# A change to a kernel

A Trainium2 kernel in raw Bass. Each change is traced through the code before it is run; then its result is given, and at the end why.

## The inputs

From the reference program:

~~~python
kernel_name = 'mk_decoder_preln_d2_seqx_r8_f08f6e'
~~~

The reference program's inputs, by name, type and shape:

~~~text
x: float32 [8, 128, 128]
ctx_768: float32 [8, 77, 96]
L0_attn_Wq: float32 [128, 1024]
L0_attn_Wkv: float32 [128, 2048]
L0_attn_Wo: float32 [1024, 128]
L0_attn_bo: float32 [128]
L0_attn_rel_emb: float32 [32, 16]
L0_xattn_Wq: float32 [128, 128]
L0_xattn_bq: float32 [128]
L0_xattn_Wk: float32 [96, 128]
L0_xattn_bk: float32 [128]
L0_xattn_Wv: float32 [96, 128]
L0_xattn_bv: float32 [128]
L0_xattn_Wo: float32 [128, 128]
L0_xattn_bo: float32 [128]
L0_ffn_gate_w: float32 [16, 128]
L0_ffn_expert_bias: float32 [16]
L0_ffn_w_gate: float32 [16, 128, 128]
L0_ffn_w_up: float32 [16, 128, 128]
L0_ffn_w_down: float32 [16, 128, 128]
L0_ffn_shared_gate_w: float32 [128, 128]
L0_ffn_shared_up_w: float32 [128, 128]
L0_ffn_shared_down_w: float32 [128, 128]
L1_attn_Wqkv: float32 [128, 384]
L1_attn_bqkv: float32 [384]
L1_attn_Wout: float32 [128, 128]
L1_attn_bout: float32 [128]
L1_attn_gamma: float32 [128]
L1_attn_beta: float32 [128]
L1_attn_W1: float32 [128, 512]
L1_attn_b1: float32 [512]
L1_attn_W2: float32 [512, 128]
L1_attn_b2: float32 [128]
L1_xattn_Wq: float32 [128, 128]
L1_xattn_bq: float32 [128]
L1_xattn_Wk: float32 [96, 128]
L1_xattn_bk: float32 [128]
L1_xattn_Wv: float32 [96, 128]
L1_xattn_bv: float32 [128]
L1_xattn_Wo: float32 [128, 128]
L1_xattn_bo: float32 [128]
L1_ffn_Wg: float32 [128, 8]
L1_ffn_W1: float32 [8, 128, 512]
L1_ffn_b1: float32 [8, 512]
L1_ffn_W2: float32 [8, 512, 128]
L1_ffn_b2: float32 [8, 128]
~~~

## The kernel

This version passes the check below. Parts that the changes do not touch are left out, as marked.

~~~python
from contextlib import ExitStack
import numpy as np
import concourse.bass as bass
from concourse import mybir
F32 = mybir.dt.float32
BF16 = mybir.dt.bfloat16
F32R = mybir.dt.float32r
ALU = mybir.AluOpType
ACT = mybir.ActivationFunctionType
AX = mybir.AxisListType.X
P = 128
B = 8
T = B * P
PAIRS = B // 2
PT2 = 2 * P
H = 16
DH0 = 64
DH = P // H
NKV = 77
CKV = 96
# ... lines 21 to 30 left out
NG = 4
HG = 4
VW = DH + 1
CLASSES = [(0, 2, 1, 0), (2, 4, 2, 256), (6, 4, 4, 512), (10, 4, 8, 640), (14, 2, 16, 704)]
KEYCOLS = sum(P // s for s in STRIDES)
BLOCKS = [(0, 128, 0, 1), (128, 128, 1, 1), (256, 128, 2, 2), (384, 128, 4, 2), (512, 128, 6, 4), (640, 80, 10, 6)]
def free(ap, dims):
    return bass.AP(tensor=ap.tensor, offset=ap.offset, ap=[list(ap.ap[0])] + [list(d) for d in dims])
def shape_constants():
    head = np.arange(P) // DH
    head_of = (head[:, None] == np.arange(H)[None, :]).astype(np.float32)
    own = np.zeros((P, H), np.float32)
    for _, rows, h0, nh in BLOCKS:
        at = 0
# ... lines 45 to 61 left out
    earlier = (np.arange(P)[:, None] < np.arange(P)[None, :]).astype(np.float32)
# ... lines 63 to 66 left out
def keep_busy(pe, bank, tables, count):
    pick, ident_bf = tables[:2]
    for _ in range(count):
        pe.matmul(bank[:, 0:4 * P], ident_bf[0:CKV, :], pick[:, 0:4, :], start=True, stop=True)
def program(nc, a, out, scratch, spread0):
    ctx = ExitStack()
    def tools(stack, tag):
        def sb(name, shape, dt=F32):
            return stack.enter_context(nc.sbuf_tensor(f"{tag}{name}", shape, dt))
# ... lines 76 to 80 left out
    sb, _, gsem = tools(ctx, "")
    x_all = sb("x_all", [P, B, P])
    xn_all = sb("xn_all", [P, B, P])
    xnT_all = sb("xnT_all", [P, T])
    consts = sb("consts", [P, 2 * P + 2 * H + E1 + HG])
    ident = consts[:, 0:P]
    earlier_f = consts[:, P:2 * P]
    head_of = consts[:, 2 * P:2 * P + H]
    own = consts[:, 2 * P + H:2 * P + 2 * H]
# ... lines 90 to 101 left out
    earlier = sb("earlier", [P, P], BF16)
# ... lines 103 to 111 left out
    tables = (pick, ident_bf, earlier, ones, gate_w, ebias, wg, b2, x_done, routing)
# ... lines 113 to 117 left out
    stats_done, mv_done, rstd_done, normed, turn_done, copied = (
# ... lines 119 to 122 left out
    HB = B // 2
# ... lines 124 to 175 left out
    def attention0():
        SC = float(DH0) ** -0.5
        GROUPS = 4 * B
        BLOCK = 4
        TURN, PV, DOWN, ADD, NORM = 2, 3, 4, 5, 6
# ... lines 181 to 205 left out
        def v_unit(g):
            return next(out_of(k)[1] for k, (what, j, of) in enumerate(fills)
                        if what == "v" and of == g // BLOCK and j == (g % BLOCK) // 2)
        def place(g):
            block, bb = divmod(g, BLOCK)
            half, hg = divmod(block, NG)
            return block, half, hg, bb
        with ExitStack() as st:
# ... lines 214 to 229 left out
            pT = [sb(f"pT{j}", [P, HG, P]) for j in range(2)]
# ... lines 231 to 238 left out
            sbk = ps("score", (P, 2, 512))
            tb = [ps(f"turn{j}", (P, HG, P)) for j in range(2)]
            pvf = ps("pv")
            pvb = pvf[:, 0:2 * P].rearrange("p (c q) -> p c q", c=2)
# ... lines 243 to 259 left out
            def scores():
                return sbk[:, :, 0:2 * P]
            def pairs(t):
                return t[:, :, :].rearrange("p (r c) k -> p r (c k)", r=2)
            @block.sync
            def _(sp):
# ... lines 266 to 271 left out
                sp.dma_start(wkv[:, 0:H * DH0], a["L0_attn_Wkv"][:, 0:H * DH0]).then_inc(S["ld_qk"], 16)
# ... lines 273 to 275 left out
                for hg in range(NG):
                    table = bass.AP(tensor=scratch.tensor, offset=2 * P * HG * hg, ap=[[1, P], [2 * P, HG], [1, P]])
                    sp.dma_start(reversed0[:, HG * hg:HG * hg + HG, :], table).then_inc(S["ld_bias0" if hg == 0 else "ld_bias1"], 16)
                    if hg == 0:
                        sp.dma_start(wkv[:, H * DH0:2 * H * DH0], a["L0_attn_Wkv"][:, H * DH0:2 * H * DH0]).then_inc(
# ... lines 281 to 301 left out
            def _(pe):
# ... lines 303 to 321 left out
                def fill(k_):
                    what, j, of = fills[k_]
                    bank = fb[k_ % 2]
# ... lines 325 to 333 left out
                    elif what == "v":
                        half, hg = divmod(of, NG)
                        if of == 0 and j == 0:
                            pe.wait_ge(S["ld_v"], 16)
                        for i in range(2):
                            b = HB * half + 2 * j + i
                            mm = pe.matmul(bank[:, 2 * P * i:2 * P * i + 2 * P], xnT_all[:, P * b:P * b + P],
                                           wkv[:, H * DH0 + 2 * P * hg:H * DH0 + 2 * P * hg + 2 * P], start=True, stop=True)
                    else:
                        half, hg = divmod(of, NG)
                        pe.wait_ge(copied, half + 1)
                        w = wq if what == "q" else wkv
                        c = 2 * hg + j
                        mm = pe.matmul(bank[:, :], w[:, P * c:P * c + P], xnT_all[:, HT * half:HT * half + HT],
# ... lines 348 to 356 left out
                for n in range(len(fills_at)):
                    if n < GROUPS:
                        of, half, hg, bb = place(n)
                        if bb == 0:
                            pe.wait_ge(S["qk_out"], needed("qk", of))
                        if n >= 1:
                            pe.wait_ge(S["biased"], n)
                        for pr in range(2):
                            for par in range(2):
                                at = slice(DH0 * par, DH0 * par + DH0)
# ... lines 367 to 372 stand in the diff
                        if g >= 2:
                            pe.wait_ge(S["turned_out"], g - 1)
                        else:
                            pe.wait_ge(S["vx_out"], 8)
                        for h in range(HG):
                            mm = pe.transpose(tb[g % 2][:, h, :], p[g % 3][:, h, :], ident)
                        mm.then_inc(S["turn_done"], 1)
                    for k_ in fills_at[n]:
                        fill(k_)
# ... lines 382 to 400 stand in the diff
                        pe.wait_ge(S["oT_out"], g + 1)
                        if half == 1 and hg == 0 and bb == 0:
                            pe.wait_ge(S["x_out"], HB)
                        if hg == NG - 1 and bb >= 1:
                            pe.wait_ge(S["x_out"], HB * half + bb)
                        for c in range(2):
                            mm = pe.matmul(yb[:, bb, :], oT[g % 2][:, c, :], wo[:, 2 * hg + c, :],
                                           start=(hg == 0 and bb == 0 and c == 0), stop=(hg == NG - 1 and c == 1),
# ... lines 409 to 411 left out
            def _(act):
# ... lines 413 to 420 left out
                act.preload_act_table(ACT.Exp)
                act.wait_ge(S["k_mm"], 1)
                act.activation(relT[:, :], p_rel, ACT.Copy).then_inc(S["rel_out"], 1)
# ... lines 424 to 431 left out
                def bias_out(hg):
                    act.wait_ge(S["ld_bias0" if hg == 0 else "ld_bias1"], 16 if hg == 0 else 16 * (NG - 1))
                    act.activation(free(bias0[:, HG * hg, :], [[P, 2], [2 * P, 2], [1, P]]),
                                   free(reversed0[:, HG * hg, P - 1:P], [[2 * P, 2], [P, 2], [-1, P]]),
                                   ACT.Copy).then_inc(S["bias_out"], 1)
                def fill_out(k_):
                    what, j, of = fills[k_]
                    bank = fb[k_ % 2]
# ... lines 440 to 442 left out
                    if what == "x":
                        width = P * len(j)
                        act.activation(xnT_all[:, P * j[0]:P * j[0] + width], bank[:, 0:width], ACT.Copy).then_inc(S["xT_out"], 1)
                    else:
                        if of >= 2:
                            act.wait_ge(S["scores_done"], BLOCK * (of - 1))
                        act.activation((q if what == "q" else k)[of % 2][:, j, :], bank[:, :], ACT.Copy).then_inc(S["qk_out"], 1)
# ... lines 450 to 454 left out
                for n in range(len(fills_at)):
                    g = n - 1
                    if 0 <= g < GROUPS:
                        act.wait_ge(S["max_done"], g + 1)
                        if g >= 3:
                            act.wait_ge(S["turn_done"], g - 2)
# ... lines 461 to 463 left out
                        done.then_inc(S["exp_done"], 1)
# ... lines 465 to 467 left out
                    if 0 <= g < GROUPS:
                        act.wait_ge(S["turn_done"], g + 1)
                        if g >= 2:
                            act.wait_ge(S["pv_done"], g - 1)
                        act.activation(pT[g % 2][:, :, :], tb[g % 2][:, :, :], ACT.Copy).then_inc(S["turned_out"], 1)
# ... lines 473 to 475 left out
            def _(dve):
                dve.memset(ctxT[CKV:CKV + 1, :], 1.0).then_inc(S["ones_set"], 1)
                for l in range(2):
                    dve.memset(vx[l][:, :, :, DH], 1.0).then_inc(S["ones_set"], 1)
# ... lines 480 to 489 left out
                for b in range(B):
                    dve.wait_ge(rstd_done, b // HB + 1)
                    dve.tensor_scalar(xn_all[:, b, :], x_all[:, b, :], mv[:, b, 0:1], rstd[:, b:b + 1],
                                      ALU.subtract, ALU.mult).then_inc(normed, 1)
                def context_values_out(c):
                    dve.wait_ge(S["vx_mm"], c + 1)
                    for l in range(2):
                        src = p_v[c].rearrange("p (b l h d) -> p b l h d", b=2, l=2, d=DH)[:, :, l, :, :]
                        dve.tensor_copy(vx[l][:, 2 * c:2 * c + 2, :, 0:DH], src).then_inc(S["vx_out"], 1)
                def fill_out(k_):
                    what, j, of = fills[k_]
# ... lines 501 to 503 left out
                    if of >= 2:
                        dve.wait_ge(S["pv_done"], BLOCK * (of - 2) + 2 * j + 2)
                    dve.tensor_copy(v[of % 2][:, 2 * j:2 * j + 2, :].rearrange("p b d -> p (b d)"),
                                    fb[k_ % 2][:, :]).then_inc(S["v_out"], 1)
                for k_ in range(len(FIRST)):
                    fill_out(k_)
                for n in range(len(fills_at)):
                    if n < GROUPS:
                        of, half, hg, bb = place(n)
                        dve.wait_ge(S["scores_done"], n + 1)
                        if n < HG:
                            dve.wait_ge(S["bias_out"], 1)
                        elif n < HG * NG:
                            dve.wait_ge(S["bias_out"], hg + 1)
                        if n >= 3:
                            dve.wait_ge(S["exp_done"], n - 2)
                        dve.scalar_tensor_tensor(out=pairs(s[n % 3]), in0=scores(), scalar=SC,
                                                 in1=bias0[:, HG * hg:HG * hg + HG, :].rearrange("p (r c) k -> p r (c k)", r=2),
                                                 op0=ALU.mult, op1=ALU.add).then_inc(S["biased"], 1)
# ... lines 523 to 542 left out
                        dve.tensor_copy(oT[g % 2][:, :, :], pvb).then_inc(S["oT_out"], 1)
                    g = n - ADD
                    if 0 <= g < GROUPS and place(g)[2] == NG - 1:
                        _, half, _, bb = place(g)
# ... lines 547 to 557 left out
                    if 0 <= g < GROUPS and place(g)[2] == NG - 1:
                        _, half, _, bb = place(g)
# ... lines 560 to 597 left out
    def cross_attention(l, loads=None):
        SC = float(DH) ** -0.5
        STEPS = 2 * B
        SLOTS = B + 2
        EXP, TURN, PV = 1, 2, 3
        OUT, BACK, NORM, SLOT, ADD, STATS = PV + 1, PV + 2, PV + 3, PV + 4, PV + 5, PV + 6
        WEIGHTS = TURN - EXP + 1
        KEEP = PV - TURN + 1
        END = 2 * SLOTS + SLOT
        bo = (bo_x0, bo_x1)[l]
        with ExitStack() as st:
# ... lines 609 to 612 left out
            pT = [sb(f"pT{j}", [NKV, 2, HG * P]) for j in range(KEEP)]
# ... lines 614 to 618 left out
            sbk = [ps(f"score{j}", (P, 2, 512)) for j in range(2)]
            tb = ps("turn", (P, 2, 512))
            ob = ps("pv", (P, 4 * P))
# ... lines 622 to 640 left out
            def scores(n):
                return sbk[n % 2][:, :, 0:HG * NKV].rearrange("p u (h k) -> p u h k", h=HG)
# ... lines 643 to 647 left out
            def _(pe):
# ... lines 649 to 654 left out
                for n in range(END):
# ... lines 656 to 666 left out
                    if n < STEPS:
# ... lines 668 to 670 left out
                        for u in range(2):
                            at = 32 * (2 * (n % 2) + u)
# ... lines 673 to 699 left out
                    if 0 <= k < STEPS:
# ... lines 701 to 704 left out
                        for u in range(2):
                            hg = 2 * (k % 2) + u
# ... lines 707 to 723 left out
            def _(act):
# ... lines 725 to 729 left out
                for n in range(END):
# ... lines 731 to 741 left out
                    if 0 <= k < STEPS:
# ... lines 743 to 745 left out
                        act.activation(p[k % WEIGHTS][:, :, :, :], s[k % 3][:, :, :, :], ACT.Exp,
                                       scale=SC).then_inc(S["exp_done"], 1)
# ... lines 748 to 772 left out
                            dve.tensor_reduce(m[n % 3][:, :, :], scores(n), AX, ALU.max).then_inc(S["max_done"], 1)
# ... lines 774 to 842 left out
def split_weights(dve, comb, experts, parts, rest, split, before=0):
# ... lines 844 to 854 left out
def mixture0(nc, tools, spread, x_all, xnT_all, consts, tables, w_hi, w_lo, w_split):
    ident = consts[:, 0:P]
    _, _, _, _, gate_w, ebias, _, _, _, routing = tables
    HALF = T // 2
    HB = B // 2
    SHARED = E0
    UNITS = [(SHARED, 0), (SHARED, 1)] + [(e, half) for half in range(2) for e in range(E0)]
# ... lines 862 to 866 left out
    with ExitStack() as st:
        sb, ps, sem = tools(st, "e0_")
        x_hi, x_lo = (sb(n, [P, T], F32R) for n in ("x_hi", "x_lo"))
        scores, sel, left, mask, comb = (sb(n, [P, B, E0]) for n in ("scores", "sel", "left", "mask", "comb"))
# ... lines 871 to 885 left out
        S = {n: sem(n) for n in names} | routing
# ... lines 887 to 890 left out
        def _(sp):
            for half in range(2):
# ... lines 893 to 896 left out
                for u in range(N):
                    e, of = UNITS[u]
# ... lines 899 to 906 left out
        def _(pe):
# ... lines 908 to 934 left out
            def y_turned(half):
# ... lines 936 to 941 left out
                mm.then_inc(S["turn_done"], 1)
# ... lines 943 to 960 left out
        def _(act):
            def high_part(u):
# ... lines 963 to 965 left out
                act.activation(h_hi[u % 2][:, :], h[u % 2][:, :], ACT.Copy).then_inc(S["hi_done"], 1)
            def combine_out(half):
                part = slice(HALF * half, HALF * half + HALF)
                act.wait_ge(S["wT_turned"], half + 1)
                act.activation(wT[:, part], rb[0:E0, :], ACT.Copy).then_inc(S["wT_ready"], 1)
            def y_out(half):
                act.wait_ge(S["y_done"], LAST_OF[half] + 1)
                act.activation(yT[half][:, :], yb[half][:, :], ACT.Copy).then_inc(S["yT_out"], 1)
            act.wait_ge(S["logits_done"], 1)
            act.activation(scores[:, :, :], logits, ACT.Sigmoid).then_inc(S["scored"], 1)
            for half in range(2):
                part = slice(HALF * half, HALF * half + HALF)
                act.activation(x_hi[:, part], xnT_all[:, part], ACT.Copy).then_inc(S["x_hi_done"], 1)
# ... lines 979 to 995 left out
        def _(pool):
            for u in range(ROUTED, N):
# ... lines 998 to 1002 left out
                pool.tensor_tensor(gc[k % 2][:, :], g[u % 2][:, :], c[k % NC][:, :], ALU.mult).then_inc(S["weighted"], 1)
        @block.vector
        def _(dve):
            for half in range(2):
                part = slice(HALF * half, HALF * half + HALF)
                dve.wait_ge(S["x_hi_done"], half + 1)
                dve.tensor_tensor(x_lo[:, part], xnT_all[:, part], x_hi[:, part].bitcast(F32),
                                  ALU.subtract).then_inc(S["x_lo_done"], 1)
            steps = [0]
            def own_values(*made):
                for ins in made:
                    ins.then_inc(S["step"], 1)
                steps[0] += len(made)
                dve.wait_ge(S["step"], steps[0])
            def route(half):
                mine = range(HB * half, HB * half + HB)
                at = slice(HB * half, HB * half + HB)
# ... lines 1020 to 1026 left out
                dve.scalar_tensor_tensor(out=comb[:, at, :], in0=mask[:, at, :], scalar=ROUTE_SCALE,
                                         in1=free(inv[:, HB * half:HB * half + 1], [[1, HB], [0, E0]]), op0=ALU.mult,
                                         op1=ALU.mult).then_inc(S["combined"], 1)
            def values(u):
                dve.wait_ge(S["up_done"], u + 1)
                if u >= 2:
                    dve.wait_ge(S["lo_done"], u - 1)
                if u < ROUTED:
                    dve.wait_ge(S["gated"], u + 1)
                    by = g[u % 2]
                else:
                    dve.wait_ge(S["weighted"], routed(u) + 1)
                    by = gc[routed(u) % 2]
                dve.tensor_tensor(h[u % 2][:, :], ub[u % 3][:, :], by[:, :], ALU.mult).then_inc(S["made"], 1)
            def low_part(u):
# ... lines 1042 to 1044 left out
                dve.tensor_tensor(h_lo[u % 2][:, :], h[u % 2][:, :], h_hi[u % 2][:, :].bitcast(F32),
                                  ALU.subtract).then_inc(S["lo_done"], 1)
            def add_out(half):
                dve.wait_ge(S["turn_done"], half + 1)
# ... lines 1049 to 1052 left out
            for u in range(N):
                values(u)
                low_part(u)
                if u == 1:
                    route(1)
                if u == LAST_OF[0] + LAG + 2:
                    add_out(0)
            add_out(1)
def attention1(nc, a, tools, layer_norm, x_all, xn_all, xnT_all, consts, rows, cols, eps_pow, tables):
    bout, b2, gamma, beta = (rows[:, k, :] for k in (2, 3, 4, 5))
    ident = consts[:, 0:P]
    head_of = consts[:, 2 * P:2 * P + H]
# ... lines 1065 to 1087 stand in the diff
        wout = sb("wout", [P, P])
# ... lines 1089 to 1096 stand in the diff
        vm = sb("vm", [P, B, H, DH + 1])
        s = [sb(f"s{j}", [P, SPLIT]) for j in range(4)]
        p = [sb(f"p{j}", [P, SPLIT]) for j in range(4)]
        pT = [sb(f"pT{j}", [P, 4, P]) for j in range(2)]
        m = sb("m", [P, 2, H])
        r = sb("r", [P, 2, H])
        o = sb("o", [P, B, P])
        oT = sb("oT", [P, T])
        y = sb("y", [P, B, P])
        hh = sb("hh", [P, B, P])
        hT = oT
        rl = keys_or_relu[:, 0:NF * T].rearrange("p (f t) -> p f t", f=NF)
# ... lines 1109 to 1113 left out
        def loads(sp):
            sp.dma_start(wqkv[:, :], a["L1_attn_Wqkv"]).then_inc(ld, 16)
            sp.dma_start(wout[:, :], a["L1_attn_Wout"]).then_inc(ld, 16)
            sp.dma_start(w1[:, :], a["L1_attn_W1"]).then_inc(ld, 16)
            sp.dma_start(w2[:, :, :], a["L1_attn_W2"].rearrange("(f p) d -> p f d", p=P)).then_inc(ld, 16)
        layer_norm("n3_", loads)
        with ExitStack() as st:
            _, ps, sem = tools(st, "b1_")
            sbk = [ps(f"score{j}") for j in range(4)]
# ... lines 1123 to 1141 stand in the diff
                for h in range(2):
                    for j in (1, 0):
# ... lines 1144 to 1196 stand in the diff
                for b in range(B):
                    pe.wait_ge(S["oT_out"], b // HB + 1)
                    pe.matmul(sbk[2 + b // HB][:, P * (b % HB):P * (b % HB) + P], oT[:, P * b:P * b + P],
                              wout[:, :], start=True, stop=True).then_inc(S["y_done"], 1)
                keep_busy(pe, tb[0].rearrange("p j t -> p (j t)"), tables, 16)
                for h in range(2):
                    pe.wait_ge(S["h_ready"], h + 1)
                    for b in range(HB * h, HB * h + HB):
                        mm = pe.transpose(tb[h][:, b % HB, :], hh[:, b, :], ident)
                    mm.then_inc(S["hT_done"], 1)
                    pe.wait_ge(S["hT_out"], h + 1)
                    for f in range(NF):
                        if h == 1:
                            pe.wait_ge(S["relu_done"], f + 1)
                        pe.matmul(sbk[f][:, :], w1[:, P * f:P * f + P], hT[:, HT * h:HT * h + HT],
                                  start=True, stop=True).then_inc(S["up_done"], 1)
                for h in range(2):
                    for b in range(HB * h, HB * h + HB):
                        for f in range(NF):
                            pe.wait_ge(S["relu_done"], NF * h + f + 1)
                            mm = pe.matmul(pv[h][:, P * (b % HB):P * (b % HB) + P], rl[:, f, P * b:P * b + P], w2[:, f, :],
                                           start=(f == 0), stop=(f == NF - 1))
                    mm.then_inc(S["down_done"], 1)
                keep_busy(pe, tb[0].rearrange("p j t -> p (j t)"), tables, 24)
# ... lines 1221 to 1265 stand in the diff
                                   bias=cols[:, 8:9]).then_inc(S["oT_out"], 1)
                for h in range(2):
                    act.wait_ge(S["hT_done"], h + 1)
                    act.wait_ge(S["y_done"], B)
                    act.activation(hT[:, HT * h:HT * h + HT], tb[h][:, :, :], ACT.Copy).then_inc(S["hT_out"], 1)
                    for f in range(NF):
                        act.wait_ge(S["up_done"], NF * h + f + 1)
                        act.activation(rl[:, f, HT * h:HT * h + HT], sbk[f][:, :], ACT.Relu,
# ... lines 1274 to 1285 stand in the diff
                    h = slice(HB * (k % 2), HB * (k % 2) + HB)
                    pool.wait_ge(S["var_ready"], k + 1)
# ... lines 1288 to 1334 stand in the diff
                        ins.then_inc(S["step"], 1)
                    steps[0] += len(made)
                    dve.wait_ge(S["step"], steps[0])
                def halves(ap):
                    return [ap[:, HB * h:HB * h + HB, :] for h in range(2)]
                def norm(k, h):
                    of_half = range(HB * h, HB * h + HB)
                    own_values(*[dve.bn_stats(st6[:, b, :], y[:, b, :]) for b in of_half])
# ... lines 1343 to 1346 left out
                    own_values(*[dve.tensor_scalar(y[:, b, :], y[:, b, :], mv[:, b, 0:1], rstd[:, b:b + 1],
                                                   ALU.subtract, ALU.mult) for b in of_half])
                    own_values(dve.tensor_tensor(ys[h], ys[h], free(gamma, [[0, HB], [1, P]]), ALU.mult))
                ys, hs, xs, ns = halves(y), halves(hh), halves(x_all), halves(xn_all)
                own_values(*[dve.tensor_tensor(ns[h], ns[h], free(bout, [[0, HB], [1, P]]), ALU.add) for h in range(2)])
                for h in range(2):
                    dve.wait_ge(S["y_done"], HB * (h + 1))
                    own_values(dve.tensor_tensor(ys[h], sbk[2 + h][:, :].rearrange("p (b d) -> p b d", d=P),
                                                 ns[h], ALU.add))
                for h in range(2):
                    norm(h, h)
                    dve.tensor_tensor(hs[h], ys[h], free(beta, [[0, HB], [1, P]]), ALU.add).then_inc(S["h_ready"], 1)
                dve.wait_ge(S["h_ready"], 2)
                own_values(*[dve.tensor_tensor(ns[h], hs[h], free(b2, [[0, HB], [1, P]]), ALU.add) for h in range(2)],
# ... lines 1361 to 1366 left out
def mixture1(nc, a, tools, cross_attention, x_all, xn_all, xnT_all, consts, tables):
    ident = consts[:, 0:P]
    rank = consts[:, 2 * P + 2 * H:2 * P + 2 * H + E1]
    pick, ident_bf, earlier, ones, _, _, wg, b2, x_done, routing = tables
    NF = FF // P
    with ExitStack() as top:
        sb, _, top_sem = tools(top, "m1_")
# ... lines 1374 to 1383 left out
        parts = sb("parts", [P, B, CKV], BF16)
# ... lines 1385 to 1402 left out
        with ExitStack() as st:
# ... lines 1404 to 1421 left out
            UNITS = 2 * E1
# ... lines 1423 to 1690 left out
~~~

## The check

Each version is built for the chip and then run in the instruction-level simulator with its race detector on. The run must end, and the outputs must be finite and agree with the reference within bounds. A version can fail by a data race, a semaphore race, a deadlock, NaN or inf, wrong values, a read of memory that it has not written, or a refusal by the build. The simulator fills memory that was never written with NaN and refuses most reads of bytes that still belong to an earlier tile.

## Change 1, to the kernel above

~~~diff
--- before.py
+++ after.py
@@ -367,6 +367,19 @@
                                 mm = pe.matmul(scores()[:, par, P * pr:P * pr + P], q[of % 2][at, pr, P * bb:P * bb + P],
                                                k[of % 2][at, pr, P * bb:P * bb + P], start=True, stop=True)
                         mm.then_inc(S["scores_done"], 1)
+                    g = n - PV
+                    if 0 <= g < GROUPS:
+                        of, half, hg, bb = place(g)
+                        pe.wait_ge(S["turned_out"], g + 1)
+                        pe.wait_ge(S["v_out"], v_unit(g))
+                        if g >= 1:
+                            pe.wait_ge(S["oT_out"], g)
+                        for pr in range(2):
+                            for par in range(2):
+                                at = DH0 * (2 * pr + par)
+                                mm = pe.matmul(pvb[DH0 * par:DH0 * par + DH0, pr, :], v[of % 2][:, bb, at:at + DH0],
+                                               pT[g % 2][:, 2 * par + pr, :], start=True, stop=True)
+                        mm.then_inc(S["pv_done"], 1)
                     g = n - TURN
                     if 0 <= g < GROUPS:
                         pe.wait_ge(S["normed"], g + 1)
@@ -382,19 +395,6 @@
                     if n < 2:
                         context_values(2 * n)
                         context_values(2 * n + 1)
-                    g = n - PV
-                    if 0 <= g < GROUPS:
-                        of, half, hg, bb = place(g)
-                        pe.wait_ge(S["turned_out"], g + 1)
-                        pe.wait_ge(S["v_out"], v_unit(g))
-                        if g >= 1:
-                            pe.wait_ge(S["oT_out"], g)
-                        for pr in range(2):
-                            for par in range(2):
-                                at = DH0 * (2 * pr + par)
-                                mm = pe.matmul(pvb[DH0 * par:DH0 * par + DH0, pr, :], v[of % 2][:, bb, at:at + DH0],
-                                               pT[g % 2][:, 2 * par + pr, :], start=True, stop=True)
-                        mm.then_inc(S["pv_done"], 1)
                     g = n - DOWN
                     if 0 <= g < GROUPS:
                         of, half, hg, bb = place(g)
@@ -1065,23 +1065,17 @@
     own = consts[:, 2 * P + H:2 * P + 2 * H]
     SC = float(DH) ** -0.5
     NF = FF // P
+    STEPS = 2 * B
     SPLIT = 512
     GROUPS = [[c for c in CLASSES if c[3] < SPLIT], [c for c in CLASSES if c[3] >= SPLIT]]
     GBLOCKS = [[k for k in BLOCKS if k[0] < SPLIT], [k for k in BLOCKS if k[0] >= SPLIT]]
     WIDTH = [SPLIT, KEYCOLS - SPLIT]
-    VALUES = [(0, 0, 2, 1, 1, 128, None), (0, 2, 4, 2, 2, 64, 0), (0, 6, 4, 4, 4, 32, 128), (0, 10, 4, 4, 8, 16, 256),
-              (64, 14, 2, 2, 16, 8, 320)]
+    V_AT = 2 * P
+    VALUES = [(0, 2, None, P), (2, 4, 0, P), (6, 4, P, P), (10, 6, 2 * P, 80)]
+    REPEATED = [(2, 2, 64, 0), (4, 4, 32, P), (4, 8, 16, 2 * P), (2, 16, 8, 2 * P + 64)]
     XK = 336
-    NGP = 4
-    NSH = 2 * len(CLASSES)
-    NTO = 6
-    EVAC, TURN, PV, NORM = 1, 2, 3, 4
     HB = B // 2
     HT = HB * P
-    def shifts(n):
-        return len(CLASSES) * ((n + 1) // 2) + len(GROUPS[0]) * ((n + 1) % 2)
-    def turns(n):
-        return 3 * ((n + 1) // 2) + (n + 1) % 2
     with ExitStack() as top:
         sb, _, top_sem = tools(top, "a1_")
         wqkv = sb("wqkv", [P, 3 * P])
@@ -1089,8 +1083,7 @@
         w1 = sb("w1", [P, FF])
         w2 = sb("w2", [P, NF, P])
         xk = sb("xk", [P, B, XK])
-        q = sb("q", [P, T + P])
-        qs = [sb(f"qs{j}", [P, P]) for j in range(2)]
+        q = sb("q", [P, T])
         kk = sb("kk", [P, T])
         keys_or_relu = sb("keys_or_relu", [P, B * KEYCOLS])
         kb = keys_or_relu[:, :].rearrange("p (b k) -> p b k", b=B)
@@ -1123,19 +1116,12 @@
             tb = [ps(f"turn{j}", (P, 4, P)) for j in range(2)]
             pv = [ps(f"pv{j}") for j in range(2)]
             ob = [k[:, 0:H * (DH + 1)].rearrange("p (h d) -> p h d", h=H) for k in pv]
-            names = ("vm_set", "xk_ready", "qk_done", "qk_out", "q_ready", "v_done", "v_out", "kb_done", "scores_done",
+            names = ("vm_set", "xk0_ready", "xk1_ready", "qk_done", "qk_out", "v_done", "v_out", "kb_done", "scores_done",
                      "max_done", "shifted", "exp_done", "turn_done", "turned_out", "pv_done", "recip_done", "normed",
                      "oT_done", "oT_out", "y_done", "step", "var_ready", "rstd_ready", "h_ready", "hT_done", "hT_out",
                      "up_done", "relu_done", "down_done")
             S = {n: sem(n) for n in names}
             block = st.enter_context(nc.Block())
-            def pairs(engine, lag, body):
-                body(0, True, range(NGP))
-                with engine.Fori(1, PAIRS, 1) as i:
-                    body(i, False, range(NGP))
-                body(PAIRS, False, range(lag))
-            def here(first, last, g):
-                return (not first or g >= 0) and (not last or g < 0)
             @block.tensor
             def _(pe):
                 pe.wait_ge(ld, 64)
@@ -1144,53 +1130,54 @@
                         pe.matmul(sbk[2 * h + j][:, :], wqkv[:, P * j:P * j + P], xnT_all[:, HT * h:HT * h + HT],
                                   start=True, stop=True).then_inc(S["qk_done"], 1)
                 keep_busy(pe, pv[0], tables, 4)
-                for h in range(2):
-                    pe.wait_ge(S["xk_ready"], 4 * h + 4)
-                    for b in range(HB * h, HB * h + HB):
-                        for row, h0, nh, reps, _, keys, at in VALUES:
-                            lhs = xnT_all[:, P * b:P * b + P] if at is None else xk[:, b, at:at + reps * keys]
-                            mm = pe.matmul(tb[h][row:row + reps * keys, b % HB, DH * h0:DH * (h0 + nh)], lhs,
-                                           wqkv[:, 2 * P + DH * h0:2 * P + DH * (h0 + nh)], start=True, stop=True)
+                def scores(n):
+                    b, g = divmod(n, 2)
+                    pe.wait_ge(S["kb_done"], len(CLASSES) * b + (len(GROUPS[0]) if g == 0 else len(CLASSES)))
+                    if n < 4:
+                        pe.wait_ge(S["qk_out"], 2 if n < 2 else 4)
+                    else:
+                        pe.wait_ge(S["shifted"], n - 3)
+                        if g == 1:
+                            pe.wait_ge(S["v_out"], b - 1)
+                    mm = pe.matmul(sbk[n % 4][:, 0:WIDTH[g]], q[:, P * b:P * b + P], kb[:, b, SPLIT * g:SPLIT * g + WIDTH[g]],
+                                   start=True, stop=True)
+                    mm.then_inc(S["scores_done"], 1)
+                def values(b):
+                    pe.wait_ge(S[f"xk{b // HB}_ready"], 4)
+                    for h0, nh, at, n_rows in VALUES:
+                        lhs = xnT_all[:, P * b:P * b + P] if at is None else xk[:, b, at:at + n_rows]
+                        mm = pe.matmul(sbk[(2 * b + 1) % 4][0:n_rows, V_AT + DH * h0:V_AT + DH * (h0 + nh)], lhs,
+                                       wqkv[:, 2 * P + DH * h0:2 * P + DH * (h0 + nh)], start=True, stop=True)
                     mm.then_inc(S["v_done"], 1)
-                keep_busy(pe, pv[0], tables, 10)
-                def body(i, first, steps):
-                    last = isinstance(i, int) and i == PAIRS
-                    for n in steps:
-                        if not last:
-                            b, g = divmod(n, 2)
-                            pe.wait_ge(S["kb_done"], NSH * i + shifts(n))
-                            if g == 0:
-                                pe.wait_ge(S["q_ready"], 2 * i + b + 1)
-                            if not first:
-                                pe.wait_ge(S["shifted"], NSH * i + shifts(n - 4))
-                            else:
-                                pe.wait_ge(S["qk_out"], 4)
-                            pe.matmul(sbk[n][:, 0:WIDTH[g]], qs[b][:, :],
-                                      kb[:, bass.ds(2 * i + b, 1), SPLIT * g:SPLIT * g + WIDTH[g]], start=True,
-                                      stop=True).then_inc(S["scores_done"], 1)
-                        k = n - TURN
-                        if here(first, last, k):
-                            g = k % 2
-                            pe.wait_ge(S["exp_done"], NGP * i + k + 1)
-                            if first and k < 2:
-                                pe.wait_ge(S["v_out"], 6)
-                            else:
-                                pe.wait_ge(S["turned_out"], NTO * i + turns(k - 2))
-                            for j, (col, n_rows, _, _) in enumerate(GBLOCKS[g]):
-                                at = col - SPLIT * g
-                                mm = pe.transpose(tb[g][0:n_rows, j, :], p[k % 4][:, at:at + n_rows], ident)
-                            mm.then_inc(S["turn_done"], 1)
-                        k = n - PV
-                        if here(first, last, k):
-                            b, g = divmod(k, 2)
-                            pe.wait_ge(S["turned_out"], NTO * i + turns(k))
-                            if g == 0 and not (first and b < 2):
-                                pe.wait_ge(S["normed"], 2 * i + b - 1)
-                            for j, (_, n_rows, h0, nh) in enumerate(GBLOCKS[g]):
-                                mm = pe.matmul(ob[b % 2][:, h0:h0 + nh, :], pT[g][0:n_rows, j, :],
-                                               vm[0:n_rows, bass.ds(2 * i + b, 1), h0:h0 + nh, :], start=True, stop=True)
-                            mm.then_inc(S["pv_done"], 1)
-                pairs(pe, PV, body)
+                def weights_turned(n):
+                    g = n % 2
+                    pe.wait_ge(S["exp_done"], n + 1)
+                    if n >= 2:
+                        pe.wait_ge(S["turned_out"], n - 1)
+                    for j, (col, n_rows, _, _) in enumerate(GBLOCKS[g]):
+                        at = col - SPLIT * g
+                        mm = pe.transpose(tb[g][0:n_rows, j, :], p[n % 4][:, at:at + n_rows], ident)
+                    mm.then_inc(S["turn_done"], 1)
+                def outputs(n):
+                    b, g = divmod(n, 2)
+                    pe.wait_ge(S["turned_out"], n + 1)
+                    if g == 0:
+                        pe.wait_ge(S["v_out"], b + 1)
+                        if b >= 2:
+                            pe.wait_ge(S["normed"], b - 1)
+                    for j, (_, n_rows, h0, nh) in enumerate(GBLOCKS[g]):
+                        mm = pe.matmul(ob[b % 2][:, h0:h0 + nh, :], pT[g][0:n_rows, j, :], vm[0:n_rows, b, h0:h0 + nh, :],
+                                       start=True, stop=True)
+                    mm.then_inc(S["pv_done"], 1)
+                for n in range(STEPS + 2):
+                    if n < STEPS:
+                        scores(n)
+                        if n % 2 == 1:
+                            values(n // 2)
+                    if 1 <= n <= STEPS:
+                        weights_turned(n - 1)
+                    if n >= 2:
+                        outputs(n - 2)
                 for b in range(B):
                     pe.wait_ge(S["normed"], b + 1)
                     pe.transpose(sbk[b // HB][:, P * (b % HB):P * (b % HB) + P], o[:, b, :], ident).then_inc(S["oT_done"], 1)
@@ -1221,45 +1208,38 @@
             @block.scalar
             def _(act):
                 act.preload_act_table(ACT.Exp)
-                for h in range(2):
-                    for _, _, _, reps, stride, keys, at in VALUES[1:]:
+                def repeated(h, of):
+                    for reps, stride, keys, at in of:
                         act.activation(free(xk[:, HB * h, at:at + 1], [[XK, HB], [keys, reps], [1, keys]]),
                                        free(xnT_all[:, HT * h:HT * h + 1], [[P, HB], [0, reps], [stride, keys]]),
-                                       ACT.Copy).then_inc(S["xk_ready"], 1)
+                                       ACT.Copy).then_inc(S[f"xk{h}_ready"], 1)
+                def exponentials(n):
+                    act.wait_ge(S["shifted"], n + 1)
+                    if n >= 4:
+                        act.wait_ge(S["turn_done"], n - 3)
+                    act.activation(p[n % 4][:, 0:WIDTH[n % 2]], s[n % 4][:, 0:WIDTH[n % 2]], ACT.Exp,
+                                   scale=SC).then_inc(S["exp_done"], 1)
+                def weights_out(n):
+                    act.wait_ge(S["turn_done"], n + 1)
+                    if n >= 2:
+                        act.wait_ge(S["pv_done"], n - 1)
+                    if n % 2 == 0:
+                        act.activation(pT[0][:, :, :], tb[0][:, :, :], ACT.Copy).then_inc(S["turned_out"], 1)
+                    else:
+                        act.activation(pT[1][:, 0, :], tb[1][:, 0, :], ACT.Copy)
+                        act.activation(pT[1][0:80, 1, :], tb[1][0:80, 1, :], ACT.Copy).then_inc(S["turned_out"], 1)
+                for h in range(2):
                     for k, j in enumerate((1, 0)):
                         act.wait_ge(S["qk_done"], 2 * h + k + 1)
                         act.activation((q, kk)[j][:, HT * h:HT * h + HT], sbk[2 * h + j][:, :], ACT.Identity,
                                        bias=cols[:, 6 + j:7 + j]).then_inc(S["qk_out"], 1)
-                act.wait_ge(S["qk_out"], 4)
-                act.wait_ge(S["vm_set"], 3)
-                act.activation(qs[0][:, :], q[:, 0:P], ACT.Copy).then_inc(S["q_ready"], 1)
-                def body(i, first, steps):
-                    last = isinstance(i, int) and i == PAIRS
-                    for n in steps:
-                        if not last:
-                            b, g = divmod(n, 2)
-                            if g == 0:
-                                act.wait_ge(S["scores_done"], NGP * i + n + 1)
-                                act.activation(qs[1 - b][:, :], q[:, bass.ds(PT2 * i + P * (b + 1), P)],
-                                               ACT.Copy).then_inc(S["q_ready"], 1)
-                            act.wait_ge(S["shifted"], NSH * i + shifts(n))
-                            if not first:
-                                act.wait_ge(S["turn_done"], NGP * i + n - 3)
-                            act.activation(p[n][:, 0:WIDTH[g]], s[n][:, 0:WIDTH[g]], ACT.Exp,
-                                           scale=SC).then_inc(S["exp_done"], 1)
-                        k = n - EVAC
-                        if here(first, last, k):
-                            g = k % 2
-                            act.wait_ge(S["turn_done"], NGP * i + k + 1)
-                            if not first or k >= 2:
-                                act.wait_ge(S["pv_done"], NGP * i + k - 1)
-                            if g == 0:
-                                act.activation(pT[0][:, :, :], tb[0][:, :, :], ACT.Copy).then_inc(S["turned_out"], 1)
-                            else:
-                                for j, (_, n_rows, _, _) in enumerate(GBLOCKS[1]):
-                                    act.activation(pT[1][0:n_rows, j, :], tb[1][0:n_rows, j, :],
-                                                   ACT.Copy).then_inc(S["turned_out"], 1)
-                pairs(act, EVAC, body)
+                for n in range(STEPS + 1):
+                    if n < STEPS:
+                        exponentials(n)
+                    if n >= 1:
+                        weights_out(n - 1)
+                    if n in (2, 4):
+                        repeated(1, REPEATED[n - 2:n])
                 for h in range(2):
                     act.wait_ge(S["oT_done"], HB * (h + 1))
                     act.activation(oT[:, HT * h:HT * h + HT], sbk[h][:, :], ACT.Identity,
@@ -1274,12 +1254,12 @@
                                        bias=cols[:, 9 + f:10 + f]).then_inc(S["relu_done"], 1)
             @block.gpsimd
             def _(pool):
-                pool.wait_ge(S["qk_out"], 4)
-                with pool.Fori(0, B, 1) as b:
+                for b in range(B):
+                    pool.wait_ge(S["qk_out"], 2 * (b // HB) + 1)
                     for h0, nh, stride, col in CLASSES:
                         keys = P // stride
-                        dst = free(kb[:, bass.ds(b, 1), col:col + nh * keys], [[keys, nh], [1, keys]])
-                        pool.tensor_tensor(dst, free(kk[:, bass.ds(P * b, P)], [[0, nh], [stride, keys]]),
+                        dst = free(kb[:, b, col:col + nh * keys], [[keys, nh], [1, keys]])
+                        pool.tensor_tensor(dst, free(kk[:, P * b:P * b + P], [[0, nh], [stride, keys]]),
                                            free(head_of[:, h0:h0 + nh], [[1, nh], [0, keys]]),
                                            ALU.mult).then_inc(S["kb_done"], 1)
                 for k in range(4):
@@ -1288,47 +1268,52 @@
                     pool.tensor_tensor(rstd[:, h], var[:, h], eps_pow[:, h], ALU.pow).then_inc(S["rstd_ready"], 1)
             @block.vector
             def _(dve):
-                dve.memset(q[:, T:T + P], 0.0).then_inc(S["vm_set"], 1)
+                for reps, stride, keys, at in REPEATED:
+                    dve.tensor_copy(free(xk[:, 0, at:at + 1], [[XK, HB], [keys, reps], [1, keys]]),
+                                    free(xnT_all[:, 0:1], [[P, HB], [0, reps], [stride, keys]])).then_inc(S["xk0_ready"], 1)
                 dve.memset(vm[:, :, :, :], 0.0).then_inc(S["vm_set"], 1)
+                dve.wait_ge(S["vm_set"], 1)
+                dve.tensor_copy(vm[:, :, :, DH], free(own, [[0, B], [1, H]])).then_inc(S["vm_set"], 1)
                 dve.wait_ge(S["vm_set"], 2)
-                dve.tensor_copy(vm[:, :, :, DH], free(own, [[0, B], [1, H]])).then_inc(S["vm_set"], 1)
-                for h in range(2):
-                    dve.wait_ge(S["v_done"], h + 1)
-                    for r0, r1, h0, h1 in ((0, P, 0, 10), (0, 64, 10, 14), (64, 80, 14, 16)):
-                        src = tb[h][r0:r1, :, DH * h0:DH * h1].rearrange("p b (h d) -> p b h d", d=DH)
-                        dve.tensor_tensor(vm[r0:r1, HB * h:HB * h + HB, h0:h1, 0:DH], src,
-                                          free(own[r0:r1, h0:h1], [[0, HB], [1, h1 - h0], [0, DH]]),
-                                          ALU.mult).then_inc(S["v_out"], 1)
-                def body(i, first, steps):
-                    last = isinstance(i, int) and i == PAIRS
-                    for n in steps:
-                        if not last:
-                            b, g = divmod(n, 2)
-                            before = shifts(n - 1)
-                            dve.wait_ge(S["scores_done"], NGP * i + n + 1)
-                            for h0, nh, stride, col in GROUPS[g]:
-                                keys, c0 = P // stride, col - SPLIT * g
-                                dve.tensor_reduce(m[:, b, h0:h0 + nh],
-                                                  free(sbk[n][:, c0:c0 + nh * keys], [[keys, nh], [1, keys]]),
-                                                  AX, ALU.max).then_inc(S["max_done"], 1)
-                            if not first:
-                                dve.wait_ge(S["exp_done"], NGP * i + n - 3)
-                            for k, (h0, nh, stride, col) in enumerate(GROUPS[g]):
-                                keys, c0 = P // stride, col - SPLIT * g
-                                dve.wait_ge(S["max_done"], NSH * i + before + k + 1)
-                                dve.tensor_tensor(free(s[n][:, c0:c0 + nh * keys], [[keys, nh], [1, keys]]),
-                                                  free(sbk[n][:, c0:c0 + nh * keys], [[keys, nh], [1, keys]]),
-                                                  free(m[:, b, h0:h0 + nh], [[1, nh], [0, keys]]),
-                                                  ALU.subtract).then_inc(S["shifted"], 1)
-                        b, g = divmod(n - NORM, 2)
-                        if g == 1 and here(first, last, b):
-                            dve.wait_ge(S["pv_done"], NGP * i + 2 * b + 2)
-                            dve.reciprocal(r[:, b % 2, :], ob[b % 2][:, :, DH]).then_inc(S["recip_done"], 1)
-                            dve.wait_ge(S["recip_done"], 2 * i + b + 1)
-                            dve.tensor_tensor(o[:, bass.ds(2 * i + b, 1), :].rearrange("p b (h d) -> p (b h) d", d=DH),
-                                              ob[b % 2][:, :, 0:DH],
-                                              free(r[:, b % 2, :], [[1, H], [0, DH]]), ALU.mult).then_inc(S["normed"], 1)
-                pairs(dve, NORM, body)
+                seen = [0]
+                def shift(n):
+                    b, g = divmod(n, 2)
+                    bank = sbk[n % 4]
+                    parts = [(h0, nh, P // stride, col - SPLIT * g) for h0, nh, stride, col in GROUPS[g]]
+                    dve.wait_ge(S["scores_done"], n + 1)
+                    for h0, nh, keys, c0 in parts:
+                        dve.tensor_reduce(m[:, b % 2, h0:h0 + nh], free(bank[:, c0:c0 + nh * keys], [[keys, nh], [1, keys]]),
+                                          AX, ALU.max).then_inc(S["max_done"], 1)
+                    if n >= 4:
+                        dve.wait_ge(S["exp_done"], n - 3)
+                    for h0, nh, keys, c0 in parts:
+                        seen[0] += 1
+                        dve.wait_ge(S["max_done"], seen[0])
+                        ins = dve.tensor_tensor(free(s[n % 4][:, c0:c0 + nh * keys], [[keys, nh], [1, keys]]),
+                                                free(bank[:, c0:c0 + nh * keys], [[keys, nh], [1, keys]]),
+                                                free(m[:, b % 2, h0:h0 + nh], [[1, nh], [0, keys]]),
+                                                ALU.subtract)
+                    ins.then_inc(S["shifted"], 1)
+                def values_out(b):
+                    dve.wait_ge(S["v_done"], b + 1)
+                    for n_rows, h0, h1 in ((P, 0, 10), (80, 10, 16)):
+                        src = sbk[(2 * b + 1) % 4][0:n_rows, V_AT + DH * h0:V_AT + DH * h1].rearrange("p (h d) -> p h d", d=DH)
+                        ins = dve.tensor_tensor(vm[0:n_rows, b, h0:h1, 0:DH], src,
+                                                free(own[0:n_rows, h0:h1], [[1, h1 - h0], [0, DH]]), ALU.mult)
+                    ins.then_inc(S["v_out"], 1)
+                def normalised(b):
+                    dve.wait_ge(S["pv_done"], 2 * b + 2)
+                    dve.reciprocal(r[:, b % 2, :], ob[b % 2][:, :, DH]).then_inc(S["recip_done"], 1)
+                    dve.wait_ge(S["recip_done"], b + 1)
+                    dve.tensor_tensor(o[:, b, :].rearrange("p (h d) -> p h d", d=DH), ob[b % 2][:, :, 0:DH],
+                                      free(r[:, b % 2, :], [[1, H], [0, DH]]), ALU.mult).then_inc(S["normed"], 1)
+                for n in range(STEPS + 3):
+                    if n < STEPS:
+                        shift(n)
+                        if n % 2 == 1:
+                            values_out(n // 2)
+                    if n >= 4 and n % 2 == 0:
+                        normalised(n // 2 - 2)
                 steps = [0]
                 def own_values(*made):
                     for ins in made:
~~~

### Trace

1. Hunks in diff order.
   - attention0 `_(pe)`: the `g = n - PV` block moves ahead of `g = n - TURN` and the fills. It touches `pvb`, `v`, `pT`, `turned_out`, `v_out`, `oT_out`, `pv_done`.
   - attention1 constants: `STEPS`, `V_AT`, `VALUES` and `REPEATED` replace the loop constants. `q` loses its tail and `qs` goes.
   - Names: `xk0_ready`/`xk1_ready` replace `xk_ready`; `q_ready` goes.
   - PE: the value matmuls move from `tb[h]` to `sbk[(2 * b + 1) % 4]` columns from `V_AT`; the loop is unrolled as `scores`, `values`, `weights_turned`, `outputs`.
   - ACT: `repeated`, `exponentials`, `weights_out` are new.
   - Pool: static `b`, with the wait `2 * (b // HB) + 1`.
   - DVE: `xk` copies for half 0, the `vm` setup, `shift`, `values_out`, `normalised`.

2. attention0: can the earlier PV wait for something issued later? At n=3, g=0 waits `turned_out` 1. The transpose of group 0 was issued at n=2, so ACT can reach it. At n=4, `oT_out` 1 follows the PV of n=3. At n=34, g=31 needs the transpose issued at n=33. `v_out` needs fills from `fills_at` of trips below n, where before trip n itself counted. That schedule is left out, so nothing is charged to it. `context_values` runs at n=0 and 1, ahead of the first PV.

3. Shapes. `KEYCOLS` is 704 + 2·8 = 720, so `WIDTH` = [512, 208]. Values occupy columns 256 to 383 of odd banks, scores 0 to 207, so the bytes are disjoint and fit in 512 fp32. `REPEATED` fills `xk` at 0–127, 128–255, 256–319 and 320–335. `VALUES` reads 0:128, 128:256, 256:336, all written. Heads 10–15 now get 80 rows each, and `own[0:80]` masks rows by the last block's layout (4·16 + 2·8 = 80).

4. First use of banks. Query/key matmuls write `sbk[0..3]`. `scores(0)` and `scores(1)` wait `qk_out` 2, by which time banks 1 and 0 are evacuated; n=2 and 3 wait 4. Pool waits 1 for b<4 and 3 for b≥4; with the order (1, 0), those are the `kk` evacuations of halves 0 and 1. Both are right.

5. `kb_done`: n=0 waits 2, n=1 waits 5, n=8 (b=4) waits 22, n=15 waits 40, against 8·5 = 40 increments. `max_done`: `seen` runs 1,2 then 3,4,5, up to 40, and each reduction increments before its wait. `shifted` now rises once per step, on the last subtraction. ACT waits n+1 and PE waits n-3 at n≥4, both matching. The Trainium skill gives VectorE and ScalarE queues as strict FIFO, so the last of a run of instructions stands for the run.

6. Is any new read unwritten? `vm` is zeroed (`vm_set` 1), then its `DH` column is written (`vm_set` 2), then values arrive; PE waits `v_out` b+1 before reading. The half 1 `xk` copies come from ACT at n=2 (`REPEATED[0:2]`) and n=4 (`[2:4]`), and PE asks for `xk1_ready` 4 at n=9. `pT[1]` is read in rows 0:128 of j=0 and 0:80 of j=1, exactly what `weights_out` writes. The removed `qs` has no remaining reader; PE now reads `q[:, P * b:P * b + P]` under `qk_out`.

7. Do the unrolled queues close a cycle? PE at n issues `scores(n)`, then `values`, then `weights_turned(n-1)`. That asks for `exp_done` n, which needs `shift(n-1)`. DVE reaches it after `values_out` of an earlier odd step, whose matmuls PE has already issued. `normalised(0)` at DVE n=4 needs `pv_done` 2, from PE n=3. The last, `normalised(7)`, falls at n=18 inside `range(19)`. PE's `outputs(14)` at n=16 asks `normed` 6, from DVE n=14 and earlier. No cycle.

8. Slot reuse: `s[n % 4]` waits `exp_done` n-3, `p[n % 4]` waits `turn_done` n-3, and `tb[g]` waits `turned_out` n-1. `scores(5)` (b=2, bank 1) waits `shifted` 2 and `v_out` 1, covering both readers of bank 1. `scores(15)` waits `shifted` 12 and `v_out` 6, covering bank 3's previous use. The closing transposes use banks 0 and 1 after `normed`, following the last DVE reads.

9. Who touches an odd bank between `scores(n)` and `values(n // 2)`? At n=1, `mm.then_inc(S["scores_done"], 1)` releases DVE, which waits only `dve.wait_ge(S["scores_done"], n + 1)` and runs three reductions and three subtractions reading `bank = sbk[1]`. PE then calls `values(0)`, whose only wait is `S["xk0_ready"]` at 4; it writes `sbk[1][0:128, 256:384]` by four matmuls. Is PE held by `shifted` 2? No such wait exists in `values`. Is DVE held by `v_done` 1 before `shift(1)`? No, that wait is in `values_out(0)`, after the shift.

10. A middle trip: at n=7 the bank is 3. `values(3)` has `xk0_ready` satisfied long ago, so its matmuls follow `scores(7)` directly while DVE starts reducing columns 0–207 of bank 3. At n=15 the same happens in bank 3 with `values(7)`. The partitions are 0–127, so every quadrant overlaps.

11. Do disjoint columns save this? The Trainium skill's PSUM page says a TensorE write and a VectorE read in the same bank and quadrant collide even at disjoint columns, and that guarding must be by bank and quadrant, not address. attention0 also waits `S["x_out"]`, `HB * half + bb`, before writing another `bb` of `yb`, whose columns differ from those DVE reads. The old attention1 put values in `tb[h]` and read them only after `v_done`, so this pairing is new. Neither access is ordered with the other.

12. Weighing: counts, shapes, first writes and queue order hold in the printed lines. The left-out `fills_at` leaves a small chance of a hang in attention0. The strongest finding is the unordered use of each odd score bank by `values(b)` on PE and `shift(2b+1)` on DVE, recurring on all eight batches. The bytes do not overlap, so a check that looked only at bytes would let it through. The forecast is a PSUM bank conflict, reported as a data race.

Verdict before the run: it fails with a data race (chance of passing: 36 in 100).

### Result

The version failed with a data race.

~~~text
PsumBankConflict: PSUM bank conflict (core 0): DVE READ(b1_score1) and the earlier PE WRITE(b1_score1) both use PSUM bank 1, partitions 0-31, and nothing orders them: the earlier instruction is PE instruction #1320 and engine DVE is only synchronized with PE instructions through #1316.
Prior Instruction I-4412 :  PE Matmult out=[dt.float32@b1_score1_set+336:[[512, 80], [1, 48]]] in=[dt.float32@a1_wqkv_set+336:[[384, 128], [1, 48]], dt.float32@a1_xk_set+256:[[2688, 128], [1, 80]]] start_tensor_calc=True stop_tensor_calc=True tile_size=(128, 128) tile_position=(0, 0)  update:S[b1_v_done]++1
Current Instruction I-5027 : DVE TensorReduce wait:S[b1_scores_done]>=2 out=[dt.float32@a1_m_set+6:[[32, 128], [1, 4]]] in=[dt.float32@b1_score1_set:[[512, 128], [32, 4], [1, 32]]] op=AluOpType.max axis=AxisListType.X  update:S[b1_max_done]++1
~~~

## Why change 1 failed

Another version passed the same check. Against the failing version (the hunks that bear on the fault; one other is left out):

~~~diff
--- before.py
+++ after.py
@@ -1130,25 +1130,26 @@
                         pe.matmul(sbk[2 * h + j][:, :], wqkv[:, P * j:P * j + P], xnT_all[:, HT * h:HT * h + HT],
                                   start=True, stop=True).then_inc(S["qk_done"], 1)
                 keep_busy(pe, pv[0], tables, 4)
+                def values(b):
+                    pe.wait_ge(S[f"xk{b // HB}_ready"], 4)
+                    if b >= 2:
+                        pe.wait_ge(S["v_out"], b - 1)
+                    for h0, nh, at, n_rows in VALUES:
+                        lhs = xnT_all[:, P * b:P * b + P] if at is None else xk[:, b, at:at + n_rows]
+                        pe.matmul(sbk[(2 * b + 1) % 4][0:n_rows, V_AT + DH * h0:V_AT + DH * (h0 + nh)], lhs,
+                                       wqkv[:, 2 * P + DH * h0:2 * P + DH * (h0 + nh)], start=True, stop=True)
                 def scores(n):
                     b, g = divmod(n, 2)
-                    pe.wait_ge(S["kb_done"], len(CLASSES) * b + (len(GROUPS[0]) if g == 0 else len(CLASSES)))
                     if n < 4:
                         pe.wait_ge(S["qk_out"], 2 if n < 2 else 4)
                     else:
                         pe.wait_ge(S["shifted"], n - 3)
-                        if g == 1:
-                            pe.wait_ge(S["v_out"], b - 1)
+                    if g == 1:
+                        values(b)
+                    pe.wait_ge(S["kb_done"], len(CLASSES) * b + (len(GROUPS[0]) if g == 0 else len(CLASSES)))
                     mm = pe.matmul(sbk[n % 4][:, 0:WIDTH[g]], q[:, P * b:P * b + P], kb[:, b, SPLIT * g:SPLIT * g + WIDTH[g]],
                                    start=True, stop=True)
                     mm.then_inc(S["scores_done"], 1)
-                def values(b):
-                    pe.wait_ge(S[f"xk{b // HB}_ready"], 4)
-                    for h0, nh, at, n_rows in VALUES:
-                        lhs = xnT_all[:, P * b:P * b + P] if at is None else xk[:, b, at:at + n_rows]
-                        mm = pe.matmul(sbk[(2 * b + 1) % 4][0:n_rows, V_AT + DH * h0:V_AT + DH * (h0 + nh)], lhs,
-                                       wqkv[:, 2 * P + DH * h0:2 * P + DH * (h0 + nh)], start=True, stop=True)
-                    mm.then_inc(S["v_done"], 1)
                 def weights_turned(n):
                     g = n % 2
                     pe.wait_ge(S["exp_done"], n + 1)
@@ -1172,8 +1173,6 @@
                 for n in range(STEPS + 2):
                     if n < STEPS:
                         scores(n)
-                        if n % 2 == 1:
-                            values(n // 2)
                     if 1 <= n <= STEPS:
                         weights_turned(n - 1)
                     if n >= 2:
@@ -1295,7 +1294,7 @@
                                                 ALU.subtract)
                     ins.then_inc(S["shifted"], 1)
                 def values_out(b):
-                    dve.wait_ge(S["v_done"], b + 1)
+                    dve.wait_ge(S["scores_done"], 2 * b + 2)
                     for n_rows, h0, h1 in ((P, 0, 10), (80, 10, 16)):
                         src = sbk[(2 * b + 1) % 4][0:n_rows, V_AT + DH * h0:V_AT + DH * h1].rearrange("p (h d) -> p h d", d=DH)
                         ins = dve.tensor_tensor(vm[0:n_rows, b, h0:h1, 0:DH], src,
~~~

The rule comes from the message and the Trainium skill's PSUM page: TensorE and VectorE accesses to one bank and quadrant must be ordered, even at disjoint columns.

In trip n=1, `scores(1)` ends with `mm.then_inc(S["scores_done"], 1)`. PE then runs `values(0)`, whose only wait is `xk0_ready` at 4. Its four matmuls write columns 256 to 383 of `sbk[1]`. DVE waits only for `scores_done` 2, then reduces columns 0 to 207 of that bank.

The message fits. DVE is synchronized through #1316, the scores matmul, and #1320 is the fourth value matmul: offset 336 is 256 + 8·10, and the input is `xk` at 256 with 80 rows. The reduction is head 6's class, the first of `shift(1)`.

The repair calls `values(b)` before the scores matmul and drops the later call. MATMULs complete in program order by the skill, so `scores_done` 2b+2 now covers both writes. `values_out` waits for that count. `values` also waits for `v_out` b-1, so the previous use of the bank is finished. This is a cure by ordering.

A chip would be harmed when the accesses overlap: the skill gives a `PSUM_COLLISION` error and mostly wrong data for colliding readers (not run).

The trace in hindsight. The forecast was right. Step 9 decided it, with the same bank, same trip and same pair of engines as the message; step 11 supplied the disjoint-column rule. 

The recount agrees: widths 512 and 208, `kb_done` 2, 5, 22 and 40, `scores(5)` on `shifted` 2 and `v_out` 1, `scores(15)` on 12 and 6, the last `normalised(7)` at n=18.

Step 2 left `fills_at` open. No printed hunk of the passing version touches that attention0 order, but one hunk is left out, so its run speaks against a hang in the simulator only if that hunk leaves the order alone. Step 11's remark on `yb` rests partly on left-out lines, since the increments of `x_out` are not printed. The collisions it names for later batches are not shown by the message, which stops at n=1.

To carry over. When a change moves a second matmul result into spare columns of a PSUM bank that VectorE reads, check that the semaphore releasing the reader is raised after the last matmul into that bank, not only after the one whose columns are read, or that the later matmul waits for the reader.
